# A change to a kernel

A Trainium2 kernel in raw Bass. Each change is traced through the code before it is run; then its result is given, and at the end why.

## The inputs

The reference program's inputs, by name, type and shape:

~~~text
x: float32 [8, 512, 256]
ctx_768: float32 [8, 1024, 192]
L0_xattn_w_q: float32 [256, 1024]
L0_xattn_w_kv: float32 [192, 2048]
L0_xattn_w_out: float32 [1024, 256]
L0_xattn_b_out: float32 [256]
L0_ffn_Wr: float32 [256, 8]
L0_ffn_br: float32 [8]
L0_ffn_W1: float32 [8, 256, 256]
L0_ffn_b1: float32 [8, 256]
L0_ffn_W2: float32 [8, 256, 256]
L0_ffn_b2: float32 [8, 256]
L1_xattn_q_w: float32 [256, 256]
L1_xattn_q_b: float32 [256]
L1_xattn_k_w: float32 [256, 192]
L1_xattn_k_b: float32 [256]
L1_xattn_v_w: float32 [256, 192]
L1_xattn_v_b: float32 [256]
L1_xattn_o_w: float32 [256, 256]
L1_xattn_o_b: float32 [256]
L1_ffn_W_in: float32 [256, 1024]
L1_ffn_b_in: float32 [1024]
L1_ffn_W_out: float32 [1024, 256]
L1_ffn_b_out: float32 [256]
~~~

## The kernel

This version passes the check below. Parts that the changes do not touch are left out, as marked.

~~~python
from contextlib import ExitStack
import concourse.bass as bass
from concourse import mybir
F32 = mybir.dt.float32
F32R = mybir.dt.float32r
I32 = mybir.dt.int32
U32 = mybir.dt.uint32
ALU = mybir.AluOpType
ACT = mybir.ActivationFunctionType
AX = mybir.AxisListType
P = 128
B, NQ, D = 8, 512, 256
NK, DC = 1024, 192
DC1 = DC - P
QT = NQ // P
KT = NK // P
# ... lines 17 to 19 left out
NP = H0 // 2
# ... lines 21 to 26 left out
NG, GH = 4, 4
# ... lines 28 to 36 left out
class Pair:
    def __init__(self, b, p, half, parity):
# ... lines 39 to 41 left out
        self.loads = b * (NP // 2) + half + 1
def pair(b, p):
    return Pair(b, p, p // 2, p % 2)
# ... lines 45 to 53 left out
def scale_rows(nc, dve, xb, mv, rstd, xn, s_rstd, count, s_done):
    dve.wait_ge(s_rstd, count)
    for qt in range(QT):
        nc.vector.tensor_scalar(xn[:, qt, :], xb[qt], mv[:, qt, 0:1], rstd[:, qt:qt + 1],
                                ALU.subtract, ALU.mult).then_inc(s_done, 1)
# ... lines 59 to 61 left out
def first_attention(nc, ident, ident_r, ones, mhalf, d, wq_parts, wk_parts, ctx_parts, x_next):
    with ExitStack() as ctx:
# ... lines 64 to 67 left out
        def sem(name):
            return ctx.enter_context(nc.semaphore("a0_" + name))
# ... lines 70 to 87 left out
        k_hh = sb("k_hh", [P, 2, 2, NK], F32R)
        k_lm = sb("k_lm", [P, 2, 2, NK], F32R)
# ... lines 90 to 96 left out
        kh_n = sb("kh_n", [P, NK], F32R)
        kl_n = sb("kl_n", [P, NK], F32R)
        ql_n = sb("ql_n", [P, NQ], F32R)
        qz = sb("qz", [P, 2, NQ], F32R)
# ... lines 101 to 103 left out
        ps_m = psum("m", [P, 2, 512])
        ps_o = psum("o", [P, NQ])
        ps_x = psum("x", [P, NQ])
        out_banks = [ps_o[:], ps_x[:], ps_m[:, 0, :], ps_m[:, 1, :]]
# ... lines 108 to 121 left out
        s_w = [sem("w_loaded0"), sem("w_loaded1")]
# ... lines 123 to 128 left out
        s_qw = sem("raw_query_weights")
        s_qh = sem("query_weights_high")
        s_qlo = sem("query_weights_low")
        s_qs = sem("wq_parts_stored")
# ... lines 133 to 141 stand in the diff
        s_max = sem("max_taken")
        s_mcol = sem("max_of_halves")
        s_mrow = sem("max_rows")
        s_mkept = sem("max_rows_kept")
        s_qk = sem("scores")
# ... lines 147 to 159 left out
        STACKS = 16 * 12
# ... lines 161 to 165 left out
        pieces_k = k_hh[:].rearrange("p u h k -> p (u h) k")
# ... lines 167 to 172 left out
        def _(sp):
# ... lines 174 to 177 left out
            def load_w(pr, col):
                u = pr.set
                sp.dma_start(wq[:, u, :, :].bitcast(F32),
                             wq_parts[bass.ds(col, 1), :, :, :].rearrange("a p c n -> p (a c) n")
                             ).then_inc(s_w[u], 16)
                sp.dma_start(wk[:, u, :, :].bitcast(F32),
                             wk_parts[bass.ds(col, 1), :, :, :].rearrange("a p c n -> p (a c) n")
                             ).then_inc(s_w[u], 16)
            def stack(nx, loading=None):
                u = nx.set
                heads = (slice(0, HD0), slice(HD0, P))
                def move(dst, src):
                    sp.dma_start(dst.bitcast(F32), src.bitcast(F32)).then_inc(s_stk, 16)
# ... lines 191 to 213 stand in the diff
                for half in (slice(0, DC1), slice(DC1, P)):
                    sp.dma_start(ctx_raw[half, 1, :],
                                 d["ctxT"][bass.ds(b, 1), P:DC, :].rearrange("a k n -> k (a n)")
                                 ).then_inc(s_ctx, 16)
# ... lines 218 to 220 left out
            def batch(b, first, last):
# ... lines 222 to 230 left out
                stack(pair(b, 1), pair(b, 2))
                if not first:
# ... lines 233 to 235 left out
                for p in range(2, NP - 2):
                    stack(pair(b, p), pair(b, p + 1))
                stack(pair(b, NP - 2), pair(b, NP - 1))
                stack(pair(b, NP - 1), None if last else pair(b + 1, 0))
                if not last:
                    stack(pair(b + 1, 0), pair(b + 1, 1))
# ... lines 242 to 269 left out
            load_w(pair(0, 1), 1)
            stack(pair(0, 0))
# ... lines 272 to 277 left out
        def _(pe):
            def turn_queries(b):
                pe.wait_ge(s_ln, 14 * (b + 1))
                for c in range(DCH):
                    for qt in range(QT):
                        mm = pe.transpose(ps_m[:, c, qt * P:(qt + 1) * P], xn[:, qt, c * P:(c + 1) * P],
                                          ident[:])
                mm.then_inc(s_tr, 1)
            def project_k(pr):
                u = pr.set
                if pr.g == 0:
                    pe.wait_ge(s_wh, 6)
                    pe.wait_ge(s_wl, 4)
                    pe.wait_ge(s_zero, ZEROS)
                for n in range(2):
                    keys = slice(n * 512, (n + 1) * 512)
                    for context, piece, rows in ctx_weights:
# ... lines 295 to 301 stand in the diff
                    pe.wait_ge(s_qh, DCH)
                    pe.wait_ge(s_qlo, DCH)
                    high, low = high_q[:, :, 0:P], low_q[:, :, 0:P]
                else:
                    pe.wait_ge(s_w[u], 32 * (pr.loads - 1 + u))
                    high, low = wq[:, u, 0:DCH, :], wq[:, u, DCH:, :]
                if pr.g != 0:
                    pe.wait_ge(s_mkept, 2 * pr.g)
                for c in range(DCH):
# ... lines 311 to 321 stand in the diff
                          kh_n[:, n * 512:(n + 1) * 512], start=True, stop=True).then_inc(s_mx, 1)
            def max_rows(pr):
                pe.wait_ge(s_mcol, pr.g + 1)
# ... lines 325 to 331 stand in the diff
                    mm = pe.matmul(ps_x[0:HD0 + 2, qt * P:(qt + 1) * P], mcol[:, qt, :],
                                   ident_r[:], start=True, stop=True)
                mm.then_inc(s_mrow, 1)
            def scores(pr, t, among=None):
                u = pr.set
                keys = slice(t * P, (t + 1) * P)
                if t == 0:
                    pe.wait_ge(s_stk, STACKS * (pr.g + 1))
                if t >= 2:
                    pe.wait_ge(s_exp, KT * pr.g + t - 1)
                for hd in range(2):
                    pe.matmul(ps_t[t % 2][:, hd, :], k_hh[:, u, hd, keys], q_hl[:, u, hd, :],
                              start=True, stop=False)
                if among is not None:
                    max_scores(*among)
                for hd in range(2):
                    if t == 0:
                        pe.wait_ge(s_mkept, 2 * pr.g + 1 + hd)
                    mm = pe.matmul(ps_t[t % 2][:, hd, :], k_lm[0:HD0 + 2, u, hd, keys],
                                   q_hm[0:HD0 + 2, u, hd, :], start=False, stop=True)
                mm.then_inc(s_qk, 1)
            def probs_v(pr, t):
                pe.wait_ge(s_exp, KT * pr.g + t + 1)
                for hd in range(2):
                    mm = pe.matmul(ps_o[hd * HD0:(hd + 1) * HD0, :],
                                   v_all[:, t, (2 * pr.p + hd) * HD0:(2 * pr.p + hd + 1) * HD0],
                                   prob[:, t % RING, hd, :],
                                   start=(t == 0), stop=(t == KT - 1))
# ... lines 360 to 366 stand in the diff
                    pe.wait_ge(s_rec, QT * pr.g)
                pe.wait_ge(s_acc, (KT - 1) * (pr.g + 2))
                for hd in range(2):
                    mm = pe.matmul(ps_x[hd * HD0:(hd + 1) * HD0, :], ones[:, 0:HD0],
                                   prob_sum[:, hd, :], start=True, stop=True)
                mm.then_inc(s_den, 1)
            def attend(pr, nx, nn, turned=None):
                todo = [(nx, c) for c in range(MS)] if nx is not None else []
                def maxima(count):
                    for _ in range(min(count, len(todo))):
                        max_scores(*todo.pop(0))
                def among():
                    return todo.pop(0) if todo else None
                if pr.p == 0:
                    scores(pr, 0)
                    scores(pr, 1)
                    if pr.g:
                        pe.wait_ge(s_x, QT * (pr.g // NP))
                    maxima(2)
                elif pr.p == NP - 1:
# ... lines 387 to 440 stand in the diff
            def project_v(b, t):
                if t >= 2:
                    pe.wait_ge(s_va if t % 2 == 0 else s_vd, KT // 2 * b + t // 2)
                for n in range(2):
                    cols = slice(n * 512, (n + 1) * 512)
                    for context, piece, rows in ctx_weights:
                        mm = pe.matmul(ps_t[t % 2][:, n, :], context[:, t * P:(t + 1) * P], wv[0:rows, piece, cols],
                                       start=(piece == 0 and context is ctx_weights[0][0]), stop=(piece == 3))
# ... lines 449 to 456 left out
            def batch(b, last):
                for p in range(NP - 2):
                    attend(pair(b, p), pair(b, p + 1), pair(b, p + 2))
                if last:
                    attend(pair(b, NP - 2), pair(b, NP - 1), None)
                    attend(pair(b, NP - 1), None, None)
                else:
                    attend(pair(b, NP - 2), pair(b, NP - 1), pair(b + 1, 0), turned=b + 1)
# ... lines 465 to 471 stand in the diff
                    pe.wait_ge(s_vd, KT // 2 * (b + 2))
            pe.sem_inc(s_pv, KT)
            pe.sem_inc(s_den, 2)
# ... lines 475 to 479 left out
            first = pair(0, 0)
            for t in range(KT):
                project_v(0, t)
                if t == KT // 2 - 1:
                    pe.wait_ge(s_xnT, 1)
                    pe.wait_ge(s_xl, 1)
                    project_q(first)
                    project_k(first)
# ... lines 488 to 495 stand in the diff
            pe.wait_ge(s_vd, KT // 2)
            for b in range(B):
                batch(b, b == B - 1)
        @block.scalar
        def _(act):
            def exps(pr, t):
                act.wait_ge(s_qk, KT * pr.g + t + 1)
                act.wait_ge(s_pv, KT * (pr.g + 1) + t - RING + 1)
                act.wait_ge(s_acc, (KT - 1) * (pr.g + 1) + (max(t - RING, 1) if t >= RING else t - RING + 1))
# ... lines 505 to 519 stand in the diff
                    nc.scalar.copy(q_hm[HD0:HD0 + 2, nx.set, hd, :], ps_x[HD0:HD0 + 2, :]).then_inc(s_mkept, 1)
            def keep_o(pr):
                act.wait_ge(s_pv, KT * (pr.g + 2))
                act.wait_ge(s_ot, pr.g)
                nc.scalar.copy(o_raw[:], ps_o[:]).then_inc(s_oraw, 1)
            def split_context_high(b, c):
# ... lines 526 to 529 left out
                    out, whole = ctx_tail[:], ctx_raw[:, 1, :]
                nc.scalar.copy(out, whole).then_inc(s_ch, 1)
            def attend(pr, nx, nn, turned=None):
                for t in range(KT):
# ... lines 534 to 549 stand in the diff
                nc.scalar.copy(xnT[:], ps_m[:]).then_inc(s_xnT, 1)
            def keep_v(b, t):
                act.wait_ge(s_vps, KT * b + t + 1)
                nc.scalar.copy(v_all[:, t, :], ps_t[0][:].rearrange("p a n -> p (a n)")).then_inc(s_va, 1)
            def batch(b, last):
                for p in range(NP - 2):
                    attend(pair(b, p), pair(b, p + 1), pair(b, p + 2))
                if last:
                    attend(pair(b, NP - 2), pair(b, NP - 1), None)
                    attend(pair(b, NP - 1), None, None)
                else:
                    attend(pair(b, NP - 2), pair(b, NP - 1), pair(b + 1, 0), turned=b + 1)
                    attend(pair(b, NP - 1), pair(b + 1, 0), pair(b + 1, 1))
# ... lines 563 to 565 left out
            nc.scalar.copy(ident_r[:], recip[:, 0:P]).then_inc(s_id, 1)
            act.wait_ge(s_id, 1)
            for hd in range(2):
                for u in range(2):
                    nc.scalar.mul(k_lm[HD0:HD0 + 2, u, hd, :],
                                  ident[HD0:HD0 + 2, HD0 + hd:HD0 + hd + 1].to_broadcast([2, NK]), -1.0
# ... lines 572 to 575 left out
            for whole, high, second, _low in split_tasks():
                nc.scalar.copy(high, whole).then_inc(s_wh, 1)
                if second is not None:
                    nc.scalar.copy(second, whole).then_inc(s_wh, 1)
            keep_turned(0)
            act.wait_ge(s_qw, 16 * DCH)
            for c in range(DCH):
                nc.scalar.copy(high_q[:, c, :], raw_q[:, c, :]).then_inc(s_qh, 1)
# ... lines 584 to 587 left out
            first = pair(0, 0)
            act.wait_ge(s_zero, ZEROS)
            split_high_q(first)
            split_high_k(first)
# ... lines 592 to 599 stand in the diff
        def _(dve):
            rows = [xn[:, qt, :] for qt in range(QT)]
            first_rows = [x_res[:, qt, :] for qt in range(QT)]
            def split_context_low(b, c):
                dve.wait_ge(s_ch, 2 * b + c + 1)
                if c == 0:
                    low, whole, high = ctx_low[:], ctx_raw[:, 0, :], ctx_high[:]
                else:
                    low, whole, high = ctx_tail[DC1:P, :], ctx_raw[DC1:P, 1, :], ctx_tail[DC1:P, :]
                nc.vector.tensor_tensor(low, whole, high, ALU.subtract).then_inc(s_cl, 1)
# ... lines 610 to 624 stand in the diff
                nc.vector.tensor_reduce(mhalves[:, qt, hd, n:n + 1], ps_m[:, n, :],
                                        AX.X, ALU.max).then_inc(s_max, 1)
            def join_max(nx):
                dve.wait_ge(s_max, MS * (nx.g + 1))
                dve.wait_ge(s_mrow, nx.g)
                nc.vector.tensor_reduce(mcol[:, :, HD0:HD0 + 2], mhalves[:], AX.X, ALU.max).then_inc(s_mcol, 1)
            def invert(pr, qt):
                if qt == 0:
                    dve.wait_ge(s_den, pr.g + 3)
# ... lines 634 to 640 stand in the diff
                        for qt in range(QT):
                            if before is not None and INVERTED_AT[qt] == c:
                                invert(before, qt)
                        take_max(nx, c)
                    join_max(nx)
                elif before is not None:
                    for qt in range(QT):
                        invert(before, qt)
                if split is not None:
                    split_context_low(split, 0)
                    split_turned_low(split)
                    split_context_low(split, 1)
                if measured is not None:
                    dve.wait_ge(s_xin, 16 * measured)
                    row_statistics(nc, dve, rows, stats, mv, veps[:], s_ln, 14 * measured)
                if scaled is not None:
                    b, qt = scaled
# ... lines 658 to 665 stand in the diff
                                      ).then_inc(s_vd, 1)
            def batch(b, last):
                attend(None, pair(b, 1), pair(b, 2), measured=None if last else b + 1)
                for p in range(NP - 4):
                    attend(pair(b, p), pair(b, p + 2), pair(b, p + 3), scaled=None if last else (b + 1, p))
                attend(pair(b, NP - 4), pair(b, NP - 2), pair(b, NP - 1))
                if last:
                    attend(pair(b, NP - 3), pair(b, NP - 1), None)
                    attend(pair(b, NP - 2), None, None)
                else:
                    attend(pair(b, NP - 3), pair(b, NP - 1), pair(b + 1, 0), split=b + 1)
                    attend(pair(b, NP - 2), pair(b + 1, 0), pair(b + 1, 1))
                    keep_v(b + 1, 1)
                for qt in range(QT):
                    invert(pair(b, NP - 1), qt)
# ... lines 681 to 692 left out
            for n, (whole, high, _second, low) in enumerate(split_tasks()):
                dve.wait_ge(s_wh, n // 2 * 3 + n % 2 + 1)
                nc.vector.tensor_tensor(low, whole, high, ALU.subtract).then_inc(s_wl, 1)
            split_turned_low(0)
            for c in range(DCH):
                dve.wait_ge(s_qh, c + 1)
                nc.vector.tensor_tensor(low_q[:, c, :], raw_q[:, c, :], high_q[:, c, :], ALU.subtract
                                        ).then_inc(s_qlo, 1)
# ... lines 701 to 713 stand in the diff
        def _(pool):
            for n, part in enumerate((wv[DC1:P, 3, :], pieces_k[DC1:P, 3, :], qz[:], mcol[:, :, 0:HD0])):
                if n:
# ... lines 717 to 740 left out
            def batch(b, last):
# ... lines 742 to 744 left out
                for p in range(NP - 2):
                    add_probs(b * NP + p + 1)
                    normalise(pair(b, p))
                add_probs(b * NP + NP - 1)
                normalise(pair(b, NP - 2))
                normalise(pair(b, NP - 1))
# ... lines 751 to 757 left out
def experts(nc, x_sb, ident, mhalf, d, x_before):
    with ExitStack() as ctx:
# ... lines 760 to 763 left out
        def sem(name):
            return ctx.enter_context(nc.semaphore("e_" + name))
# ... lines 766 to 807 left out
        s_w = [sem("w_loaded0"), sem("w_loaded1")]
# ... lines 809 to 815 left out
        def _(sp):
# ... lines 817 to 821 left out
            def load_x(first, last, landed):
                for b in range(first, last):
# ... lines 824 to 829 left out
            def load_two(i, first):
                for u in range(2):
                    if not first:
                        sp.wait_ge(s_x, QT * (2 * i + u))
                    for k in range(2):
# ... lines 835 to 837 left out
                        sp.dma_start(w1[:, u, k], d["w1"][one].rearrange("e (c k) n -> k (e c) n", k=P)
                                     ).then_inc(s_w[u], 16)
                        sp.dma_start(w2[:, u, k], d["w2"][one].rearrange("e (c k) n -> k (e c) n", k=P)
                                     ).then_inc(s_w[u], 16)
                        sp.dma_start(b1[:, u, k], d["b1"][one].rearrange("e p t -> p (e t)")
                                     ).then_inc(s_w[u], 16)
                        sp.dma_start(b2[:, u, k], d["b2"][one].rearrange("e p n -> p (e n)")
                                     ).then_inc(s_w[u], 16)
                    if first and u == 0:
# ... lines 847 to 852 left out
        def _(pe):
# ... lines 854 to 869 left out
            def two_batches(i, last):
                for u in range(2):
                    b = 2 * i + u
                    pe.wait_ge(s_xnT, b + 1)
                    pe.wait_ge(s_w[u], 128 * (i + 1))
# ... lines 875 to 899 left out
        def _(act):
            def keep_turned(b):
                act.wait_ge(s_tr, b + 1)
                nc.scalar.copy(xnT[:, :, bass.ds(b * NQ, NQ)], ps_tr[:]).then_inc(s_xnT, 1)
            def two_batches(i, last):
                for u in range(2):
                    b = 2 * i + u
                    for n in range(4):
                        act.wait_ge(s_h, 4 * b + n + 1)
                        if n == 0:
                            act.wait_ge(s_y, QT * b)
                            act.wait_ge(s_w[u], 128 * (i + 1))
# ... lines 912 to 920 left out
        def _(dve):
# ... lines 922 to 928 left out
            nc.vector.tensor_scalar(xn8[:], x8[:], mv8[:, 0:1], rs8[:], ALU.subtract, ALU.mult).then_inc(s_rt, 1)
# ... lines 930 to 962 left out
        def _(pool):
# ... lines 964 to 968 left out
            def two_batches(i, last):
                for u in range(2):
# ... lines 971 to 973 left out
                    pool.wait_ge(s_w[u], 128 * (i + 1))
# ... lines 975 to 982 left out
                    nc.gpsimd.tensor_tensor(xb, xb, bias[:].unsqueeze(1).to_broadcast([P, QT, D]),
                                            ALU.subtract).then_inc(s_bt, 1)
# ... lines 985 to 988 left out
def second_attention(nc, x_sb, ident, ident_r, mhalf, d, ctx_parts, x_dram, spare, s_win, s_xs):
    with ExitStack() as ctx:
# ... lines 991 to 994 left out
        def sem(name):
            return ctx.enter_context(nc.semaphore("a1_" + name))
# ... lines 997 to 1019 left out
        qz = sb("qz", [P, 2, GH, NQ], F32R)
# ... lines 1021 to 1030 left out
        ps_m = psum("m", [P, 2, 512])
        ps_o = psum("o", [P, NQ])
        ps_x = psum("x", [P, NQ])
        out_banks = [ps_o[:], ps_x[:], ps_m[:, 0, :], ps_m[:, 1, :]]
# ... lines 1035 to 1046 left out
        s_kq = sem("vq_projected")
        s_hi = sem("vq_split_hi")
        s_lo = sem("vq_split_lo")
# ... lines 1050 to 1057 left out
        s_mrow = sem("max_rows")
        s_mkept = sem("max_rows_kept")
        s_qk = sem("scores")
# ... lines 1061 to 1101 left out
        def banks_of(n):
            order = "".join("".join(row) for row in PLACES[n])
            return [ps_x[:] if k == "x" else ps_m[:, order[:c].count("m") % 2, :] for c, k in enumerate(order)]
        FIRST_BANKS = [ps_m[:, c % 2, :] for c in range(CMB)]
# ... lines 1106 to 1111 left out
        first_banks = [ps_x[:], ps_m[:, 0, :], ps_m[:, 1, :]]
# ... lines 1113 to 1119 left out
        def _(sp):
# ... lines 1121 to 1124 left out
            def spread(G):
                u, k = G % 2, G // 2
                sp.wait_ge(s_hi, 3 * k + 3)
                for h in range(GH):
                    rows = rows_of_head(u, h)
                    sp.dma_start(qz[rows, u, h, :].bitcast(F32), qh[rows, k % 2, :].bitcast(F32)).then_inc(s_qz[u], 16)
            def stack(G):
                u, k = G % 2, G // 2
                if k == 0:
                    sp.wait_ge(s_lo, 3)
                else:
                    sp.wait_ge(s_mkept, 2 * G)
                for h in range(GH):
                    rows = rows_of_head(u, h)
                    for dst, src in ((0, vh), (1, vh), (2, vl)):
                        sp.dma_start(vs[QD * dst:QD * dst + HD1, u, h, :].bitcast(F32),
                                     src[rows, k % 2, :].bitcast(F32)).then_inc(s_st[u], 16)
                    for dst, src in ((0, qh), (1, ql), (2, qh)):
                        sp.dma_start(qs[QD * dst:QD * dst + HD1, u, h, :].bitcast(F32),
                                     src[rows, k % 2, :].bitcast(F32)).then_inc(s_st[u], 16)
# ... lines 1145 to 1149 left out
            def batch(b, left):
                G = NG * b
                if left:
                    sp.wait_ge(s_kq, 3 * (2 * b + 1) + 2)
# ... lines 1154 to 1159 left out
                if not left:
                    sp.wait_ge(s_kq, 3 * 2 * B)
# ... lines 1162 to 1182 left out
        def _(pe):
            x_free = [(s_mkept, 0)]
            def turn_queries(b, c, bank=ps_x[:]):
# ... lines 1186 to 1192 left out
            def project(k, c, between=None, bank=None):
                out = ps_x[:] if bank is None else bank
                if bank is None:
                    pe.wait_ge(*x_free[0])
                    x_free[0] = (s_lo, 3 * k + c + 1)
                cols = slice(P * (k % 2), P * (k % 2 + 1))
                if c < 2:
                    keys = slice(c * 512, (c + 1) * 512)
                    for step, (context, piece, rows) in enumerate(ctx_weights):
                        mm = pe.matmul(out, wv[0:rows, piece, cols], context[:, keys],
# ... lines 1203 to 1205 left out
                    mm.then_inc(s_kq, 1)
                else:
# ... lines 1208 to 1210 left out
                    pe.matmul(out, wq[:, 1, k % 2, :], xnT[:, 1, :], start=False, stop=True).then_inc(s_kq, 1)
            def max_scores(G, u, c, out, taken):
                qt, h, k = c // (2 * GH), c // 2 % GH, c % 2
                if c == 0:
                    pe.wait_ge(s_hi, 3 * (G // 2) + 3)
                    pe.wait_ge(s_qz[u], SPREAD * (G // 2 + 1))
                if taken is not None:
                    pe.wait_ge(s_max, CMB * G + taken + 1)
                pe.matmul(out, qz[:, u, h, qt * P:(qt + 1) * P],
                          vh[:, G // 2 % 2, k * 512:(k + 1) * 512],
                          start=True, stop=True).then_inc(s_mx, 1)
            def max_rows(G, u):
                pe.wait_ge(s_mc, G + 1)
                for qt in range(QT):
                    mm = pe.matmul(ps_x[0:3 * QD + GH, qt * P:(qt + 1) * P], mcol[:, qt, :], ident_r[:],
                                   start=True, stop=True)
                mm.then_inc(s_mrow, 1)
            def scores(G, u, t, j):
                keys = slice(t * P, (t + 1) * P)
                if t > 0:
                    pe.wait_ge(s_exp, 2 * KT * G + 2 * t + j - 1)
                else:
                    pe.wait_ge(s_mkept, 2 * G + 1 + j)
                for h in range(2):
                    mm = pe.matmul(ps_t[j][:, h, :], vs[:, u, 2 * j + h, keys], qs[:, u, 2 * j + h, :],
                                   start=True, stop=True)
                mm.then_inc(s_qk, 1)
            def probs_v(G, n, t):
                pe.wait_ge(s_exp, 2 * KT * G + 2 * t + 2)
                for h in range(GH):
                    mm = pe.matmul(ps_o[QD * h:QD * h + VW, :], v_all[:, t, GH * n + h, :],
                                   prob[:, t % RB, h, :], start=(t == 0), stop=(t == KT - 1))
                mm.then_inc(s_pv, 1)
            def attend(b, n, left):
# ... lines 1245 to 1248 left out
                def maxima(place):
                    if not kinds:
                        return
                    for kind in place:
                        c = issued[0]
                        if kind == "x":
                            pe.wait_ge(*x_free[0])
                            x_free[0] = (s_max, CMB * (G + 1) + c + 1)
                            max_scores(G + 1, (n + 1) % 2, c, banks[c], None)
                        else:
                            same = [k for k in range(c) if kinds[k] == "m"][-2:]
                            max_scores(G + 1, (n + 1) % 2, c, banks[c], same[0] if len(same) == 2 else None)
                        issued[0] += 1
                block = (G + 3) // 2 if n % 2 else G // 2 + 1
                ahead = block < 2 * B
                def pieces(t, between):
                    if ahead and n == 2 and t == TURNS[1]:
                        turn_queries(b + 1, 1)
                    if ahead and n % 2 == 0 and t == Q_AT:
                        if n == 2:
                            pe.wait_ge(s_xnT, DCH * (b + 2))
                        project(block, 2, lambda: maxima(between))
                    elif ahead and n % 2 and t in V_AT:
                        if n == 1:
                            pe.wait_ge(s_ctx, 48 * (b + 2))
                        project(block, V_AT.index(t), lambda: maxima(between))
                    else:
                        maxima(between)
                first, second, values, piece, between = range(5)
                for t in range(KT):
                    at = PLACES[n][t]
                    maxima(at[first])
                    if t == 0:
                        pe.wait_ge(s_st[u], STACK * (2 * b + n // 2 + 1))
                    scores(G, u, t, 0)
                    maxima(at[second])
                    scores(G, u, t, 1)
                    maxima(at[values])
# ... lines 1287 to 1290 left out
                    if t >= 1:
                        probs_v(G, n, t - 1)
                    maxima(at[piece])
                    pieces(t, at[between])
                if n < NG - 1 or left:
                    maxima(PLACES[n][KT][first])
                    pe.wait_ge(*x_free[0])
                    max_rows(G + 1, (n + 1) % 2)
                    x_free[0] = (s_mkept, 2 * (G + 1) + 2)
                probs_v(G, n, KT - 1)
            def project_v(b, t):
# ... lines 1302 to 1304 left out
                for step, (context, piece, rows) in enumerate(ctx_weights):
                    mm = pe.matmul(o, context[:, t * P:(t + 1) * P], wv[0:rows, piece, :],
                                   start=(step == 0), stop=(piece == 3))
                mm.then_inc(s_vps, 1)
            def turn_outputs(b):
                for n in range(NG):
                    pe.wait_ge(s_on, NG * b + n + 1)
                    for c in range(DCH):
                        mm = pe.transpose(ps_m[:, c, n * P:(n + 1) * P], o_n[:, n, c * P:(c + 1) * P], ident[:])
# ... lines 1314 to 1348 left out
            pe.wait_ge(s_lo, 3)
# ... lines 1350 to 1355 left out
            max_rows(0, 0)
# ... lines 1357 to 1364 left out
        def _(act):
# ... lines 1366 to 1370 left out
            def split_high(k, c, bank=ps_x[:]):
                act.wait_ge(s_kq, 3 * k + c + 1)
                out = vh[:, k % 2, c * 512:(c + 1) * 512] if c < 2 else qh[:, k % 2, :]
                nc.scalar.activation(out, bank, ACT.Identity,
                                     bias=(bvp if c < 2 else bqp)[:, k % 2:k % 2 + 1]).then_inc(s_hi, 1)
            def keep_turned(b, c, bank=ps_x[:]):
                act.wait_ge(s_tr, DCH * b + c + 1)
                nc.scalar.copy(xnT[:, c, :].rearrange("p (j r) -> p r j", j=JQ),
                               bank.rearrange("p (r j) -> p r j", j=JQ)).then_inc(s_xnT, 1)
            def keep_max_rows(G, u):
                act.wait_ge(s_mrow, G + 1)
                for j in range(2):
                    nc.scalar.copy(qs[3 * QD:3 * QD + GH, u, 2 * j:2 * j + 2, :],
                                   ps_x[3 * QD:3 * QD + GH, :].unsqueeze(1).to_broadcast([GH, 2, NQ])
# ... lines 1385 to 1402 left out
            def batch(b, left):
# ... lines 1404 to 1406 left out
                nc.scalar.copy(oT[:], ps_m[:]).then_inc(s_ot, 1)
            tasks = list(split_tasks())
            def split_weights(which):
                for whole, high, second, _low in which:
                    nc.scalar.copy(high, whole).then_inc(s_wh, 1)
                    if second is not None:
                        nc.scalar.copy(second, whole).then_inc(s_wh, 1)
# ... lines 1414 to 1436 left out
        def _(dve):
            def rows_of(b):
                return [x_sb[:, bass.ds(b * QT + qt, 1), :].rearrange("p a f -> p (a f)") for qt in range(QT)]
            def split_low(k, c, bank=ps_x[:]):
                dve.wait_ge(s_hi, 3 * k + c + 1)
                half = slice(c * 512, (c + 1) * 512)
                high, low = (vh[:, k % 2, half], vl[:, k % 2, half]) if c < 2 else (qh[:, k % 2, :], ql[:, k % 2, :])
                nc.vector.scalar_tensor_tensor(low, bank, (bvp if c < 2 else bqp)[:, k % 2:k % 2 + 1], high,
                                               ALU.add, ALU.subtract).then_inc(s_lo, 1)
# ... lines 1446 to 1466 left out
            def attend(b, n, left):
# ... lines 1468 to 1472 left out
                if n < NG - 1 or left:
                    for c in range(CMB):
# ... lines 1475 to 1478 left out
                        if c in lows:
                            split_low(block, lows[c])
                        take_max(G + 1, (n + 1) % 2, c, banks[c])
                    combine(G + 1, (n + 1) % 2)
                elif n > 0:
# ... lines 1484 to 1508 left out
            def split_weights(which):
                for n in which:
                    whole, high, _second, low = tasks[n]
                    dve.wait_ge(s_wh, n // 2 * 3 + n % 2 + 1)
                    nc.vector.tensor_tensor(low, whole, high, ALU.subtract).then_inc(s_wl, 1)
# ... lines 1514 to 1517 left out
            for c in range(3):
                split_low(0, c, first_banks[c])
# ... lines 1520 to 1522 left out
            for c in range(CMB):
                if c - 3 in FIRST_PROJECTIONS:
                    split_low(1, FIRST_PROJECTIONS.index(c - 3))
# ... lines 1526 to 1534 left out
        def _(pool):
            fills = [(wv[DC1:P, 3].bitcast(F32), 0.0), (qz[:].bitcast(F32), 0.0),
# ... lines 1537 to 1562 left out
def quantised_layer(nc, ident, ones, mhalf, d, x_dram, out, spare, s_win, s_xs):
    x_view = x_dram.rearrange("(t p) f -> p t f", p=P)
    out_view = out.rearrange("(t p) f -> p t f", p=P)
    with ExitStack() as ctx:
        def sb(name, shape, dt=F32, to=ctx):
            return to.enter_context(nc.sbuf_tensor("f_" + name, shape, dt))
        def quantise_weights(dve, w, whole, top, s, inv, loaded, need, s_wq):
# ... lines 1570 to 1586 left out
            nc.vector.tensor_scalar(whole, flat, MAGIC, None, ALU.subtract).then_inc(s_wq, 1)
        def psum(name, shape, to=ctx):
            return to.enter_context(nc.psum_tensor("f_" + name, shape, F32))
        def sem(name):
            return ctx.enter_context(nc.semaphore("f_" + name))
# ... lines 1592 to 1607 left out
        def whole_amax(block, key, cols, steps, turned):
            part, row, low, every, scale, inv = amax[key]
            @block.tensor
            def _(pe):
                pe.wait_ge(steps, 1)
                pe.transpose(ps_a[0:1, 0:P], part[:], ident[:]).then_inc(turned, 1)
                pe.wait_ge(steps, 3)
                pe.matmul(ps_a[:, P:P + 1], ones[0:1, :], low[:], start=True, stop=True).then_inc(turned, 1)
            @block.vector
            def _(dve):
                nc.vector.tensor_reduce(part[:], cols[:], AX.X, ALU.max).then_inc(steps, 1)
                dve.wait_ge(turned, 1)
# ... lines 1620 to 1622 left out
                dve.wait_ge(turned, 2)
# ... lines 1624 to 1633 left out
        with ExitStack() as ab:
            win = sb("win", [P, DCH, FF], F32R, to=ab)
            xnT = sb("xnT", [P, DCH, B * NQ], to=ab)
            with ExitStack() as a:
# ... lines 1638 to 1656 left out
                with nc.Block() as block:
# ... lines 1658 to 1692 left out
                    def _(act):
                        for r in range(2):
                            act.wait_ge(s_wt, r + 1)
                            nc.scalar.copy(win[:, :, r * 512:(r + 1) * 512], ps_w[:]).then_inc(s_wk, 1)
                        with act.Fori(0, B) as b:
                            act.wait_ge(s_tr, b + 1)
                            nc.scalar.copy(xnT[:, :, bass.ds(b * NQ, NQ)], ps_tr[:]).then_inc(s_xnT, 1)
# ... lines 1700 to 1748 left out
            with nc.Block() as block:
                @block.vector
                def _(dve):
# ... lines 1752 to 1755 left out
                    def low(b, u):
                        dve.wait_ge(s_xh, b + 1)
                        nc.vector.scalar_tensor_tensor(x_low[:, u], xnT[:, :, bass.ds(b * NQ, NQ)], MAGIC,
                                                       x_high[:, u], ALU.subtract, ALU.subtract
# ... lines 1760 to 1781 left out
                def _(pe):
                    with pe.Fori(0, B // 2) as i:
                        for u in range(2):
                            b = 2 * i + u
                            pe.wait_ge(s_xlo, b + 1)
                            for ft in range(FFT):
                                if ft >= 4:
                                    pe.wait_ge(s_g, FFT * b + ft - 3)
                                elif ft == 0:
                                    pe.wait_ge(s_g, FFT * b)
                                for c in range(DCH):
                                    for part in (x_high, x_low):
                                        mm = pe.matmul(ps_h[:, ft % 4, :], win[:, c, ft * P:(ft + 1) * P],
                                                       part[:, u, c, :], start=(c == 0 and part is x_high),
                                                       stop=(c == DCH - 1 and part is x_low))
# ... lines 1797 to 1830 left out
        s_w = sem("h_whole")
# ... lines 1832 to 1838 left out
        def tiles(b, first, n):
            return hid[:, first:first + n, bass.ds(b * NQ, NQ)]
        with nc.Block() as block:
# ... lines 1842 to 1860 left out
            def _(dve):
# ... lines 1862 to 1865 left out
                def low(b, k):
                    for ft in range(CT * k, CT * (k + 1)):
                        dve.wait_ge(s_high, FFT * b + ft + 1)
                        nc.vector.scalar_tensor_tensor(h_low[:, ft, :], h_int[:, ft, :], wout_inv[:, ft:ft + 1],
                                                       h_high[:, ft, :], ALU.mult, ALU.subtract
# ... lines 1871 to 1894 left out
            def _(act):
                def whole(b, k):
# ... lines 1897 to 1899 left out
                    nc.scalar.activation(h_int[:, CT * k:CT * (k + 1), :], tiles(b, CT * k, CT), ACT.Identity,
                                         bias=minus_magic[:]).then_inc(s_w, 1)
                def high(b, k):
                    act.wait_ge(s_w, CH * b + k + 1)
# ... lines 1904 to 1911 left out
                def batch(b, after):
                    for k in range(CH):
                        if k < CH - 1:
                            whole(b, k + 1)
                        elif after:
# ... lines 1917 to 1931 left out
            def _(pe):
                def batch(b, u, first):
                    if not first:
# ... lines 1935 to 1956 left out
        def sb(name, shape, to=ctx, dt=F32):
# ... lines 1958 to 1982 left out
def layouts(x, ctx_768, L0_xattn_w_q, L0_xattn_w_kv, L0_xattn_w_out, L0_xattn_b_out,
# ... lines 1984 to 1988 left out
    rows = lambda v: c(np.broadcast_to(v, (P, v.shape[-1])))
    inner = H0 * HD0
    return {
# ... lines 1992 to 1998 left out
        "bout": rows(L0_xattn_b_out),
# ... lines 2000 to 2009 left out
        "v1_b": rows(L1_xattn_v_b),
        "o1_w": c(L1_xattn_o_w.T),
        "o1_b": rows(L1_xattn_o_b),
# ... lines 2013 to 2015 left out
        "b_out2": rows(L1_ffn_b_out),
# ... lines 2017 to 2029 left out
~~~

## The check

Each version is built for the chip and then run in the instruction-level simulator with its race detector on. The run must end, and the outputs must be finite and agree with the reference within bounds. A version can fail by a data race, a semaphore race, a deadlock, NaN or inf, wrong values, a read of memory that it has not written, or a refusal by the build. The simulator fills memory that was never written with NaN and refuses most reads of bytes that still belong to an earlier tile. The race detector takes semaphore waits and drains, with what follows from them, as order. Queue order serves between TensorE's matmuls and transposes, except in the row-tile case below; on another engine it does not order a compute instruction's write after an earlier compute instruction's read, whatever the distance. It also counts as data races, when nothing orders them, two engines on one PSUM bank and 32-partition quadrant, reads included; two matmuls from different row tiles of one tiling mode into one bank and quadrant; and two Pool instructions in which different Q7 cores both read or both write the same 16 partitions, the cores being counted from each operand's start partition. A wait on an engine's compute instruction covers its earlier compute instructions. Most reads of SBUF or PSUM bytes last written under another tensor's name are refused, padding included.

## Change 1, to the kernel above

~~~diff
--- before.py
+++ after.py
@@ -133,9 +133,12 @@
         s_vps = sem("v_projected")
         s_va = sem("v_kept_by_act")
         s_vd = sem("v_kept_by_dve")
-        s_kq = sem("kq_projected")
-        s_hi = sem("kq_split_hi")
-        s_lo = sem("kq_split_lo")
+        s_kp = sem("keys_projected")
+        s_qp = sem("queries_projected")
+        s_hk = sem("keys_high")
+        s_hq = sem("queries_high")
+        s_lk = sem("keys_low")
+        s_lq = sem("queries_low")
         s_stk = sem("kq_stacked")
         s_zero = sem("zero_fills")
         s_mx = sem("max_scores")
@@ -191,23 +194,24 @@
                 if nx.g >= 2:
                     sp.wait_ge(s_qk, KT * nx.g - KT)
                 elif loading is not None:
-                    sp.wait_ge(s_kq, 3 * loading.g - 3)
+                    sp.wait_ge(s_kp, 2 * loading.g - 2)
+                    sp.wait_ge(s_qp, loading.g - 1)
                 if loading is not None:
                     load_w(loading, loading.p)
-                sp.wait_ge(s_hi, 3 * nx.g + 2)
+                sp.wait_ge(s_hk, nx.g + 1)
+                for hd in range(2):
+                    move(k_hh[heads[0], u, hd, :], kh_n[heads[hd], :])
+                    move(k_hh[heads[1], u, hd, :], kh_n[heads[hd], :])
+                sp.wait_ge(s_hq, 2 * nx.g + 2)
                 for hd in range(2):
                     move(q_hl[heads[0], u, hd, :], qz[heads[hd], hd, :])
                     move(q_hm[heads[0], u, hd, :], qz[heads[hd], hd, :])
-                sp.wait_ge(s_lo, 3 * nx.g + 2)
+                sp.wait_ge(s_lk, nx.g + 1)
+                for hd in range(2):
+                    move(k_lm[heads[0], u, hd, :], kl_n[heads[hd], :])
+                sp.wait_ge(s_lq, 2 * nx.g + 2)
                 for hd in range(2):
                     move(q_hl[heads[1], u, hd, :], ql_n[heads[hd], :])
-                sp.wait_ge(s_hi, 3 * nx.g + 3)
-                for hd in range(2):
-                    move(k_hh[heads[0], u, hd, :], kh_n[heads[hd], :])
-                    move(k_hh[heads[1], u, hd, :], kh_n[heads[hd], :])
-                sp.wait_ge(s_lo, 3 * nx.g + 3)
-                for hd in range(2):
-                    move(k_lm[heads[0], u, hd, :], kl_n[heads[hd], :])
             def load_context(b):
                 sp.dma_start(ctx_raw[:, 0, :], d["ctxT"][bass.ds(b, 1), 0:P, :].rearrange("a k n -> k (a n)")
                              ).then_inc(s_ctx, 16)
@@ -295,7 +299,7 @@
                         weights = pieces_k[0:rows, piece, 0:P] if pr.g == 0 else wk[0:rows, u, piece, :]
                         mm = pe.matmul(ps_m[:, n, :], weights, context[:, keys],
                                        start=(piece == 0 and context is ctx_weights[0][0]), stop=(piece == 3))
-                    mm.then_inc(s_kq, 1)
+                    mm.then_inc(s_kp, 1)
             def project_q(pr):
                 u = pr.set
                 if pr.g == 0:
@@ -311,11 +315,12 @@
                     pe.matmul(ps_x[:], high[:, c, :], xnT[:, c, :], start=(c == 0), stop=False)
                     pe.matmul(ps_x[:], low[:, c, :], xnT[:, c, :], start=False, stop=False)
                     mm = pe.matmul(ps_x[:], high[:, c, :], xnT_low[:, c, :], start=False, stop=(c == DCH - 1))
-                mm.then_inc(s_kq, 1)
+                mm.then_inc(s_qp, 1)
             def max_scores(pr, c):
                 hd, qt, n = c // (MS // 2), c // 2 % QT, c % 2
                 if c == 0:
-                    pe.wait_ge(s_lo, 3 * pr.g + 3)
+                    pe.wait_ge(s_lk, pr.g + 1)
+                    pe.wait_ge(s_lq, 2 * pr.g + 2)
                 elif c >= 2:
                     pe.wait_ge(s_max, MS * pr.g + c - 1)
                 pe.matmul(ps_m[:, n, :], qz[:, hd, qt * P:(qt + 1) * P],
@@ -325,7 +330,7 @@
                 if pr.g == 0:
                     pe.wait_ge(s_zero, ZEROS)
                 if pr.g == 0:
-                    pe.wait_ge(s_lo, 2)
+                    pe.wait_ge(s_lq, 2)
                 elif pr.g != 1:
                     pe.wait_ge(s_rec, QT * (pr.g - 1))
                 for qt in range(QT):
@@ -360,7 +365,7 @@
                 mm.then_inc(s_pv, 1)
             def denominators(pr, nx, nn):
                 if nn is not None:
-                    pe.wait_ge(s_lo, 3 * nn.g + 2)
+                    pe.wait_ge(s_lq, 2 * nn.g + 2)
                 elif nx is not None:
                     pe.wait_ge(s_mkept, 2 * nx.g + 2)
                 else:
@@ -387,54 +392,49 @@
                     scores(pr, 0)
                     maxima(1)
                     scores(pr, 1, among())
-                    maxima(2)
+                    maxima(3)
                 else:
                     maxima(1)
-                    scores(pr, 0)
+                    scores(pr, 0, among())
                     maxima(1)
                     scores(pr, 1, among())
                     maxima(1)
                 scores(pr, 2, among())
                 maxima(1)
-                scores(pr, 3, among())
+                scores(pr, 3, among() if pr.p == 0 else None)
                 maxima(1)
                 scores(pr, 4, among())
-                if pr.p == 0:
-                    maxima(1)
-                scores(pr, 5, among())
-                maxima(1)
                 pe.wait_ge(s_oraw, pr.g)
                 probs_v(pr, 0)
                 probs_v(pr, 1)
-                maxima(2)
                 probs_v(pr, 2)
                 probs_v(pr, 3)
+                maxima(2)
+                scores(pr, 5, among() if pr.p == 0 else None)
                 maxima(1)
                 scores(pr, 6, among())
                 maxima(1)
-                if pr.p == 0:
-                    scores(pr, 7, among())
-                else:
-                    scores(pr, 7)
+                scores(pr, 7, among() if pr.p == 0 else None)
+                maxima(2)
                 assert not todo
-                if nx is not None:
+                if turned is not None:
                     max_rows(nx)
-                if turned is not None:
                     turn_queries(turned)
-                probs_v(pr, 4)
-                probs_v(pr, 5)
-                if turned is not None:
-                    probs_v(pr, KT - 2)
-                    probs_v(pr, KT - 1)
+                    for t in range(4, KT):
+                        probs_v(pr, t)
                     pe.wait_ge(s_xnT, turned + 1)
                     pe.wait_ge(s_xl, turned + 1)
                     project_q(nn)
                     pe.wait_ge(s_cl, 2 * (turned + 1))
                     project_k(nn)
                 else:
+                    probs_v(pr, 4)
+                    probs_v(pr, 5)
+                    if nx is not None:
+                        max_rows(nx)
                     if nn is not None:
+                        project_k(nn)
                         project_q(nn)
-                        project_k(nn)
                     probs_v(pr, KT - 2)
                     probs_v(pr, KT - 1)
                 denominators(pr, nx, nn)
@@ -465,7 +465,8 @@
                     attend(pair(b, NP - 1), pair(b + 1, 0), pair(b + 1, 1))
                     for t in range(KT):
                         project_v(b + 1, t)
-                    pe.wait_ge(s_lo, 3 * NP * (b + 1) + 6)
+                    pe.wait_ge(s_lk, NP * (b + 1) + 2)
+                    pe.wait_ge(s_lq, 2 * NP * (b + 1) + 4)
                 project_out(b)
                 if not last:
                     pe.wait_ge(s_va, KT // 2 * (b + 2))
@@ -488,8 +489,8 @@
                 for c in FIRST_MAXIMA.get(t, []):
                     max_scores(first, c)
             max_rows(first)
+            project_k(pair(0, 1))
             project_q(pair(0, 1))
-            project_k(pair(0, 1))
             pe.wait_ge(s_const, 32)
             pe.wait_ge(s_sel, 4)
             pe.wait_ge(s_va, KT // 2)
@@ -505,15 +506,17 @@
                 nc.scalar.activation(prob[:, t % RING], ps_t[t % 2][:, :, :], ACT.Exp,
                                      scale=SCALE0).then_inc(s_exp, 1)
             def split_high_k(nx):
-                act.wait_ge(s_kq, 3 * nx.g + 3)
-                nc.scalar.copy(kh_n[:], ps_m[:].rearrange("p a n -> p (a n)")).then_inc(s_hi, 1)
+                act.wait_ge(s_kp, 2 * nx.g + 2)
+                if nx.g:
+                    act.wait_ge(s_stk, STACKS * nx.g)
+                nc.scalar.copy(kh_n[:], ps_m[:].rearrange("p a n -> p (a n)")).then_inc(s_hk, 1)
             def split_high_q(nx):
-                act.wait_ge(s_kq, 3 * nx.g + 1)
+                act.wait_ge(s_qp, nx.g + 1)
                 if nx.g != 0:
                     act.wait_ge(s_stk, STACKS * nx.g)
                 for hd in range(2):
                     rows = slice(hd * HD0, (hd + 1) * HD0)
-                    nc.scalar.copy(qz[rows, hd, :], ps_x[rows, :]).then_inc(s_hi, 1)
+                    nc.scalar.copy(qz[rows, hd, :], ps_x[rows, :]).then_inc(s_hq, 1)
             def keep_max_rows(nx):
                 act.wait_ge(s_mrow, nx.g + 1)
                 for hd in range(2):
@@ -534,16 +537,19 @@
                     exps(pr, t)
                     if turned is not None and t in (1, 3):
                         if t == 1:
-                            act.wait_ge(s_kq, 3 * NP * turned)
+                            act.wait_ge(s_kp, 2 * NP * turned)
                             act.wait_ge(s_cs, 48 * turned)
                         split_context_high(turned, t // 3)
                 if nx is not None:
                     keep_max_rows(nx)
                 if turned is not None:
                     keep_turned(turned)
-                if nn is not None:
+                if turned is not None:
                     split_high_q(nn)
                     split_high_k(nn)
+                elif nn is not None:
+                    split_high_k(nn)
+                    split_high_q(nn)
                 keep_o(pr)
             def keep_turned(b):
                 act.wait_ge(s_tr, b + 1)
@@ -592,8 +598,8 @@
             keep_v(0, 4)
             keep_v(0, 6)
             keep_max_rows(first)
+            split_high_k(pair(0, 1))
             split_high_q(pair(0, 1))
-            split_high_k(pair(0, 1))
             for b in range(B):
                 batch(b, b == B - 1)
         @block.vector
@@ -610,15 +616,16 @@
             def split_turned_low(b):
                 dve.wait_ge(s_xnT, b + 1)
                 nc.vector.tensor_tensor(xnT_low[:], ps_m[:], xnT[:], ALU.subtract).then_inc(s_xl, 1)
-            def split_low(nx):
+            def split_low_q(nx):
                 for hd in range(2):
-                    dve.wait_ge(s_hi, 3 * nx.g + 1 + hd)
+                    dve.wait_ge(s_hq, 2 * nx.g + 1 + hd)
                     rows = slice(hd * HD0, (hd + 1) * HD0)
                     nc.vector.tensor_tensor(ql_n[rows, :], ps_x[rows, :], qz[rows, hd, :],
-                                            ALU.subtract).then_inc(s_lo, 1)
-                dve.wait_ge(s_hi, 3 * nx.g + 3)
+                                            ALU.subtract).then_inc(s_lq, 1)
+            def split_low_k(nx):
+                dve.wait_ge(s_hk, nx.g + 1)
                 nc.vector.tensor_tensor(kl_n[:], ps_m[:].rearrange("p a n -> p (a n)"), kh_n[:],
-                                        ALU.subtract).then_inc(s_lo, 1)
+                                        ALU.subtract).then_inc(s_lk, 1)
             def take_max(nx, c):
                 dve.wait_ge(s_mx, MS * nx.g + c + 1)
                 hd, qt, n = c // (MS // 2), c // 2 % QT, c % 2
@@ -634,7 +641,7 @@
                     dve.wait_ge(s_ot, pr.g)
                 cols = slice(qt * P, (qt + 1) * P)
                 nc.vector.reciprocal(recip[:, cols], ps_x[:, cols]).then_inc(s_rec, 1)
-            INVERTED_AT = (0, 9, 11, 12)
+            INVERTED_AT = (7, 7, 8, 9)
             def attend(before, nx, nn, split=None, measured=None, scaled=None):
                 if nx is not None:
                     for c in range(MS):
@@ -658,8 +665,12 @@
                     dve.wait_ge(s_rstd, b + 1)
                     nc.vector.tensor_scalar(xn[:, qt, :], xn[:, qt, :], mv[:, qt, 0:1], rstd[:, qt:qt + 1],
                                             ALU.subtract, ALU.mult).then_inc(s_ln, 1)
-                if nn is not None:
-                    split_low(nn)
+                if split is not None:
+                    split_low_q(nn)
+                    split_low_k(nn)
+                elif nn is not None:
+                    split_low_k(nn)
+                    split_low_q(nn)
             def keep_v(b, t):
                 dve.wait_ge(s_vps, KT * b + t + 1)
                 nc.vector.tensor_copy(v_all[:, t, :], ps_t[1][:].rearrange("p a n -> p (a n)")
@@ -701,13 +712,15 @@
             first = pair(0, 0)
             for t in range(KT):
                 if t == KT // 2:
-                    split_low(first)
+                    split_low_q(first)
+                    split_low_k(first)
                 if t % 2:
                     keep_v(0, t)
                 for c in FIRST_MAXIMA.get(t, []):
                     take_max(first, c)
             join_max(first)
-            split_low(pair(0, 1))
+            split_low_k(pair(0, 1))
+            split_low_q(pair(0, 1))
             for b in range(B):
                 batch(b, b == B - 1)
         @block.gpsimd
~~~

### Trace

1. The hunks in order, facts only:
   - Semaphores: `s_kq`, `s_hi`, `s_lo` become `s_kp`/`s_qp`, `s_hk`/`s_hq`, `s_lk`/`s_lq`.
   - `stack`: new waits; the moves of `kh_n`, `qz`, `kl_n`, `ql_n` go in another order, still on `s_stk`.
   - `project_k` and `project_q`: increments on `s_kp` (2 per pair) and `s_qp` (1).
   - `max_scores`, `max_rows`, `denominators`: renamed waits.
   - PE `attend`: maxima redistributed, `max_rows` moved, `project_k` placed before `project_q` in the plain case (`ps_m`, `ps_x`, `wk`, `wq`).
   - PE batch: the wait before `project_out`.
   - PE start: `project_k(pair(0, 1))` now precedes `project_q(pair(0, 1))`.
   - ACT: `split_high_k` gains a wait on `s_stk`; orders swapped.
   - DVE: `split_low` is split in two, `INVERTED_AT` changed, orders swapped.

2. Semaphore totals. Each pair gives `s_kp` 2, `s_qp` 1, `s_hk` 1, `s_hq` 2, `s_lk` 1, `s_lq` 2. For g = 0, `stack` waits for 1, 2, 1, 2. For g = 1 with loading.g = 2 it waits `s_kp` >= 2 and `s_qp` >= 1, which pair 0 supplies. The wait `NP*(b+1)+2` on `s_lk` with b = 0 asks for pairs 0 to NP+1, and `2*NP*(b+1)+4` on `s_lq` asks for the same pairs. The old `3*NP*(b+1)+6` matches. These counts close.

3. Stack moves: 4 of `kh_n`, 4 of `qz`, 2 of `kl_n`, 2 of `ql_n`, in all 12. `STACKS = 16 * 12` agrees.

4. Does every maximum get issued exactly once? MS is 16: `hd = c // (MS // 2)`, with 4 query tiles and 2 halves per head.
   - p == 0: 2, then scores 2 gives 3, 4, scores 3 gives 5, 6, scores 4 gives 7, `maxima(2)` 9, scores 5 gives 10, 11, scores 6 gives 12, 13, scores 7 gives 14, `maxima(2)` 16.
   - p == NP-1: 1, 2, 5, then 6, 7, 8, 9, 11, 12, 13, 14, 16.
   - Others: 1, 2, 3, 4, 5, then the same tail of 11, giving 16.
   
   `assert not todo` holds on all three branches.

5. `kh_n`: formerly `split_high_q` ran first on ACT and waited `s_stk`. With K first, could ACT overwrite `kh_n` while SP still moves it? The new `act.wait_ge(s_stk, STACKS * nx.g)` in `split_high_k` stops that. DVE's overwrite of `kl_n` follows `s_hk`, and so follows the same wait. PE's reads of `kh_n` by `max_scores` precede the projection's `s_kp` increment. Closed.

6. `ps_m` in the new order: `project_k(nn)` comes after `max_rows(nx)`, which waits `s_mcol` >= nx.g+1. `join_max` had waited `s_max` >= MS*(nx.g+1), so all maxima have been read. In `project_q`, `ps_x` is guarded by `s_mkept` >= 2*pr.g. Next time, `max_scores` c = 0 waits for both lows, which follow both highs. The PSUM side is ordered.

7. `wk`: which wait covers its load once K goes first? `load_w` contains
   `sp.dma_start(wk[:, u, :, :]...).then_inc(s_w[u], 16)`.
   The read is `weights = ... else wk[0:rows, u, piece, :]` in `project_k`. Its printed waits are only those under `if pr.g == 0:` (`s_wh`, `s_wl`, `s_zero`). For pr.g != 0 it has none. The wait
   `pe.wait_ge(s_w[u], 32 * (pr.loads - 1 + u))`
   stands in `project_q`.

8. First trip, pair(0, 1): u is 1, loads is 1, so the wait would be `s_w[1]` >= 32: both `wq` and `wk` landed. The old order met this wait first and `project_k` inherited it. The new start is `max_rows(first)`, `project_k(pair(0, 1))`, `project_q(pair(0, 1))`. PE therefore reads `wk[:, 1]` before any wait on `s_w[1]`. `project_q(first)` takes the `pr.g == 0` branch, with `s_qh` and `s_qlo`.

9. Might another chain order the load? SP issues `load_w(pair(0, 1), 1)` before `stack(pair(0, 0))`, so an `s_stk` wait might seem to cover it. It does not at this point. No `s_stk` wait lies on PE before this point, since `scores` first runs in `batch`. The DVE and Pool steps that PE awaits (`s_mcol`, `s_zero`, `s_lq`) show no wait on `s_w[1]`. A few startup lines on SP and PE are left out; nothing printed carries this semaphore to PE.

10. Middle trip, attend(pair(0,0), pair(0,1), pair(0,2)): nn is pair 2, u = 0, loads = 2, needed `s_w[0]` >= 32. SP issues that load in `stack(pair(0, 1), pair(0, 2))`. PE runs `max_rows(nx)`, then `project_k(nn)` without `s_w[0]`, and only then `project_q(nn)` with it. `scores(pr, 0)` waits `STACKS * 1`, the moves of pair 0, which say nothing of this load. For pair 4 the same recurs at `s_w[0]` >= 64: the earlier wait for 32 covers only the earlier load. The DMA write and the matmul read stay unordered. Where `turned` is set, `project_q(nn)` still goes first, so that trip is covered.

11. Could a deadlock arrive earlier? At the start, ACT's `split_high_k(pair(0, 1))` waits `s_stk` >= 192; SP's stack of pair 0 needs `s_hk` 1, `s_hq` 2, `s_lk` 1, `s_lq` 2, all from the earlier splits. PE's projections do not depend on that ACT step except through counts already given. In steady state, `stack(nx)` needs `s_qk` >= KT*(nx.g-1), scores already issued. `probs_v` 0 to 3 need exponentials of scores 0 to 3, already issued, and scores 5 follows. `scores(pr, 5)` needs `s_exp` of t = 3. No cycle is seen.

12. `INVERTED_AT = (7, 7, 8, 9)`: `invert` still runs for each of the 4 tiles before `join_max`, so `s_rec` reaches QT*(g-1) for `max_rows`. The denominators of `before` are issued by PE before these maxima. Closed.

13. Weighing: counts, banks and `kh_n` reuse hold. The one fault is the lost cover of `s_w[u]` for `wk`. It is missing on every schedule, first at `project_k(pair(0, 1))` and again at most later pairs. Early data may well have landed in simulated time, making the values right, but no wait orders the DMA write before the matmul read. Unwritten weights (NaN) would appear only if the first load were late, which is less likely given the work before it. The forecast is a data race on `wk`, between the SP load and PE.

Verdict before the run: it fails with a data race (chance of passing: 4 in 100).

### Result

The version failed with a data race.

~~~text
RaceCondition: Single-core race (core 0)
READ(a0_wk) without proper synchronization with prior op WRITE(a0_wk) that updates a0_w_loaded1 to 32, but this READ only waited on a0_w_loaded1 >= 0. The prior op is SDMA packets on HWDGE queue of SP (qSPDynamicHW) engines 0,1,2,3,4,5,6,7,8,9,10,11,12,13,14,15 (#22 on engine 0).
Prior Instruction I-98 :  SP DMACopy out=[dt.float32@a0_wk_set+512:[[1024, 128], [1, 512]]] in=[dt.float32@wk_parts_set+65536:[[512, 128], [1, 512]]] queue=qSPDynamicHW mode=Copy oob_is_err=True cce_op=AluOpType.bypass single_packet=False ant_dge_precooked=True  update:S[a0_w_loaded1]+=16
Current Instruction I-1576 :  PE Matmult out=[dt.float32@a0_m_set:[[1024, 128], [1, 512]]] in=[dt.float32r@a0_ctx_high_set:[[1024, 128], [1, 512]], dt.float32r@a0_wk_set+512:[[1024, 128], [1, 128]]] start_tensor_calc=True stop_tensor_calc=False tile_size=(128, 128) tile_position=(0, 0) 
~~~

## Trying a fix

Steps 7 and 8 found this. I-98 is the `wk[:, 1]` load, the second increment, taking `a0_w_loaded1` to 32; I-1576 is `project_k(pair(0, 1))`, waiting on 0. `project_k` needs its own `s_w[u]` wait, which also mends step 10's later pairs while K stays first.

~~~diff
--- before.py
+++ after.py
@@ -294,4 +294,6 @@
                     pe.wait_ge(s_wl, 4)
                     pe.wait_ge(s_zero, ZEROS)
+                else:
+                    pe.wait_ge(s_w[u], 32 * (pr.loads - 1 + u))
                 for n in range(2):
                     keys = slice(n * 512, (n + 1) * 512)
~~~

The count covers both DMAs of the set: 32 for pair 1 and for pair 2, 64 for pair 4. SP issues each load before it waits for that pair's projection, so no cycle appears, and `project_q` keeps its wait for the turned order. Later increments follow `s_qk`, hence this wait. The remaining risk is a second fault in the reordered startup or in left-out aliases; the printed counts and bank order give no sign of one. Chance of passing: 88 in 100.

The patched version passed the check.

The run confirms that the added `else` wait closes the race, at the start and at the later pairs; the patched version was not run on a chip. It cures the fault: the first `wk` read now waits for the load. K stays ahead of Q in the plain case. `project_q` keeps its own wait, which the turned order needs. The forecast's values for pairs 2 and 4 assume `Pair.set`, which is left out.

## Why change 1 failed

By the Trainium skill's DMA page, only the full completion increment says that a DMA's data has landed. Before the change, `project_q` ran first and its `s_w[u]` wait stood ahead of the `wk` reads as well. A chip has no other order either, so stale or partly loaded weights are possible there, though the first load is issued long before its use and would likely have landed.

The trace in hindsight. The forecast was right. Steps 7 and 8 decided it: the only printed PE wait on this attention's `s_w[u]` stood in `project_q`. Set 1 for `pair(0, 1)` rested on left-out lines of `Pair`, and the message settles it. Step 9 left startup lines open; the message's ">= 0" closes that doubt. The first run stopped before step 10's later pairs. The patched version passes with the counts, the `kh_n` wait and the order of maxima left as the change made them.

To carry over. When two routines on one engine change places, list the waits that the one now going first used to inherit from the other. Check that each operand it uses is still ordered after its producer, for a DMA load by a completion wait ahead of the first read. That wait may stand in the routine itself or earlier on the same engine.
